# A change to a kernel

A Trainium2 kernel in Tile. Each change is traced through the code before it is run; then its result is given, and at the end why.

## The inputs

The reference program's inputs, by name, type and shape:

~~~text
x: float32 [2, 64, 256, 256]
L0_conv_img: float32 [2, 3, 512, 512]
L0_conv_w_pos: float32 [32, 64]
L0_conv_w_img: float32 [32, 3]
L0_conv_w_comp: float32 [64]
L1_conv_p1_in_w: float32 [256, 64]
L1_conv_p1_conv_w: float32 [128, 1, 4]
L1_conv_p1_conv_b: float32 [128]
L1_conv_p1_xproj_w: float32 [36, 128]
L1_conv_p1_dt_w: float32 [128, 4]
L1_conv_p1_dt_b: float32 [128]
L1_conv_p1_Alog: float32 [128, 16]
L1_conv_p1_D: float32 [128]
L1_conv_p1_out_w: float32 [64, 128]
L1_conv_p2_in_w: float32 [256, 64]
L1_conv_p2_conv_w: float32 [128, 1, 4]
L1_conv_p2_conv_b: float32 [128]
L1_conv_p2_xproj_w: float32 [36, 128]
L1_conv_p2_dt_w: float32 [128, 4]
L1_conv_p2_dt_b: float32 [128]
L1_conv_p2_Alog: float32 [128, 16]
L1_conv_p2_D: float32 [128]
L1_conv_p2_out_w: float32 [64, 128]
L1_conv_ln1_g: float32 [64]
L1_conv_ln1_b: float32 [64]
L1_conv_ln2_g: float32 [64]
L1_conv_ln2_b: float32 [64]
L2_conv_w_in: float32 [384, 64]
L2_conv_w_dw: float32 [384, 1, 3, 3]
L2_conv_fft_filter: float32 [384, 1, 1, 8, 5]
L2_conv_w_out: float32 [64, 192]
L3_conv_q_table: float32 [8, 8]
~~~

## The kernel

This version passes the check below. Parts that the changes do not touch are left out, as marked.

~~~python
import math
from contextlib import ExitStack
import numpy as np
import concourse.bass as bass
import concourse.tile as tile
from concourse import mybir
from concourse._compat import with_exitstack
F32 = mybir.dt.float32
BF16 = mybir.dt.bfloat16
AF = mybir.ActivationFunctionType
ALU = mybir.AluOpType
PSUM = bass.MemoryType.PSUM
DRAM = bass.MemoryType.DRAM
P = 128
C = 64
H = W = 256
HW = H * W
SUB = 512
NSUB = HW // SUB
DS = 16
RND = 1.5 * 2.0**23
def _resize_matrix(n_in, n_out):
    scale = n_in / n_out
    r = np.zeros((n_out, n_in))
    for o in range(n_out):
        w = np.maximum(0.0, 1.0 - np.abs(np.arange(n_in) - ((o + 0.5) * scale - 0.5)) / scale)
        r[o] = w / w.sum()
    return r
def _positions(n, d):
    div = np.exp(np.arange(0, d, 2, dtype=np.float32) * np.float32(-math.log(10000.0) / d))
    a = np.arange(n, dtype=np.float32)[None, :] * div[:, None]
    return np.stack([np.sin(a), np.cos(a)], axis=1).reshape(d, n)
def _fourier():
    basis, pick = [], []
    i, j = np.meshgrid(np.arange(8), np.arange(8), indexing="ij")
    for k2 in range(5):
        for k1 in range(8):
            edge = k2 in (0, 4)
            if edge and k1 > 4:
                continue
            angle = 2 * np.pi * ((k1 * i + k2 * j) % 8) / 8
            s = np.zeros((8, 5))
            if edge and k1 in (0, 4):
                s[k1, k2] = 1.0
                basis.append(np.cos(angle) / 8)
# ... lines 46 to 55 left out
def _dct():
    i, k = np.arange(8), np.arange(8)[:, None]
    d = np.cos(np.pi * (2 * i + 1) * k / 16) * np.where(k == 0, math.sqrt(1 / 8), math.sqrt(2 / 8))
    d = d.astype(np.float32).astype(np.float64)
    return np.einsum("ij,lk->iljk", d, d).reshape(64, 64)
def _two_patches(t, image_rows):
    m = np.zeros((2, 8, 8, 2, 8, 8))
    for p in range(2):
        m[p, :, :, p] = t.reshape(8, 8, 8, 8)
    m = m.transpose(0, 1, 2, 4, 3, 5)
    if image_rows:
        m = m.transpose(1, 0, 2, 3, 4, 5)
    return m.reshape(128, 128)
# ... lines 69 to 92 left out
class Kernel:
    def __init__(self, ctx, tc, a, out):
        self.tc, self.nc, self.a, self.out = tc, tc.nc, a, out
        self.const = ctx.enter_context(tc.tile_pool(name="const", bufs=1))
        self.dram = ctx.enter_context(tc.tile_pool(name="dram", bufs=1, space=DRAM))
        self.ident = self.load("c_ident")
        self.pair = self.load("c_pair")
        self.block = self.load("c_block")
    def load(self, name, pool=None):
        ap = self.a[name]
        t = (pool or self.const).tile(list(ap.shape), F32, name=f"t_{name}", tag=f"t_{name}")
        self.nc.sync.dma_start(t, ap)
        return t
    def load2(self, name, pool):
        ap = self.a[name]
        t = pool.tile([P, ap.shape[1]], F32, name=f"t_{name}", tag=f"t_{name}")
        for b in range(2):
            self.nc.sync.dma_start(t[b * C : (b + 1) * C], ap)
        return t
    def scratch(self, name, shape=(P, HW)):
        return self.dram.tile(list(shape), F32, name=name, tag=name)
    def new_stats(self, name):
        return self.const.tile([P, 132, 6], F32, name=name, tag="stats", bufs=2)
    def group_norm(self, name, stats, n):
        nc = self.nc
        with self.tc.tile_pool(name=f"gn_{name}", bufs=1) as pool, self.tc.tile_pool(
            name=f"gnp_{name}", bufs=1, space=PSUM
        ) as psum:
            mv = pool.tile([P, 2], F32, name="mv")
            nc.vector.bn_aggr(mv, stats[:, :n, :].rearrange("p n s -> p (n s)"))
            ps = psum.tile([P, 2], F32, name="gnps")
            nc.tensor.matmul(ps, self.pair, mv, start=True, stop=True)
            mg = pool.tile([P, 2], F32, name="mg")
            nc.vector.tensor_copy(mg, ps)
            d = pool.tile([P, 1], F32, name="d")
            nc.vector.tensor_sub(d, mv[:, 0:1], mg[:, 0:1])
            d2 = pool.tile([P, 1], F32, name="d2")
            nc.vector.tensor_mul(d2, d, d)
            ps2 = psum.tile([P, 1], F32, name="gnps2")
            nc.tensor.matmul(ps2, self.pair, d2, start=True, stop=True)
            var = pool.tile([P, 1], F32, name="var")
            nc.vector.scalar_tensor_tensor(var, mg[:, 1:2], 1e-5, ps2, ALU.add, ALU.add)
            half = pool.tile([P, 1], F32, name="half")
            nc.gpsimd.memset(half, -0.5)
            scale = self.const.tile([P, 1], F32, name=f"gns_{name}", tag=f"gns_{name}")
            nc.gpsimd.tensor_tensor(scale, var, half, ALU.pow)
            shift = self.const.tile([P, 1], F32, name=f"gnb_{name}", tag=f"gnb_{name}")
            nc.vector.scalar_tensor_tensor(shift, mg[:, 0:1], -1.0, scale, ALU.mult, ALU.mult)
        return scale, shift
    def affine_patches(self, pool, name, in_, coeffs, **kw):
        t = pool.tile([P, W // 16, P], F32, name=name, **kw)
        self.affine(
            t.rearrange("p g (i c) -> p i g c", c=16),
            in_.rearrange("p i (g c) -> p i g c", c=16),
            coeffs,
        )
        return t
    def affine(self, out, in_, coeffs):
        self.nc.scalar.activation(out, in_, AF.Identity, scale=coeffs[0], bias=coeffs[1])
    def input_stats(self, x):
# ... lines 153 to 155 left out
        with self.tc.tile_pool(name="in", bufs=3) as pool:
            for i in range(HW // n):
                t = pool.tile([P, n], F32, name="xin")
# ... lines 159 to 164 left out
    def resize(self, rimg):
        nc, a = self.nc, self.a
        with self.tc.tile_pool(name="rs", bufs=2) as pool, self.tc.tile_pool(
            name="rsp", bufs=2, space=PSUM
        ) as psum:
            rt = pool.tile([P, 4, 256], F32, name="rt", bufs=1)
            nc.sync.dma_start(rt, a["c_resize"].rearrange("(k p) n -> p k n", p=P))
            for i in range(6):
                src = pool.tile([P, 4, 512], F32, name="src")
                nc.sync.dma_start(src, a["img"][i].rearrange("(k p) w -> p k w", p=P))
                mid = pool.tile([P, 4, 256], F32, name="mid")
                for wt in range(4):
                    ps = psum.tile([P, 256], F32, name="rps")
# ... lines 178 to 182 left out
                dst = pool.tile([P, 2, 256], F32, name="dst")
                for ht in range(2):
                    ps = psum.tile([P, 256], F32, name="rps")
# ... lines 186 to 191 left out
    def layer0(self, x, y, coeffs):
        nc, tc, a = self.nc, self.tc, self.a
        R = 8
# ... lines 195 to 201 left out
        with ExitStack() as ctx:
            keep = ctx.enter_context(tc.tile_pool(name="l0k", bufs=1))
            pool = ctx.enter_context(tc.tile_pool(name="l0", bufs=2))
            pos = self.load("c_pos", keep)
            wc = self.load2("w_comp", keep)
            wcomp = keep.tile([P, P], F32, name="wcomp")
            nc.vector.tensor_scalar(wcomp, self.block, wc, None, ALU.mult)
            w_e = keep.tile([38, P], F32, name="w_e")
            w_y = keep.tile([32, P], F32, name="w_y")
# ... lines 211 to 216 left out
            by_row = keep.tile([P, H], F32, name="by_row")
            with tc.tile_pool(name="l0pr", bufs=1, space=PSUM) as psum:
                ps = psum.tile([P, H], F32, name="rowps")
                nc.tensor.matmul(ps, w_y, pos, start=True, stop=True)
                nc.vector.tensor_copy(by_row, ps)
            rts = [keep.tile([38, R, W], F32, name=f"rt{i}", tag=f"rt{i}") for i in range(2)]
            for t in rts:
                nc.vector.tensor_copy(t[0:32], pos.unsqueeze(1).to_broadcast([32, R, W]))
            gs = [keep.tile([P, R + 6, W + 4], F32, name=f"g{i}", tag=f"g{i}") for i in range(2)]
            es = [keep.tile([P, R + 6, W + 4], F32, name=f"e{i}", tag=f"e{i}") for i in range(2)]
            moved = {
                n: [
                    keep.tile([P, 2, W + 4], F32, name=f"mv{n}{i}", tag=f"mv{n}{i}")
# ... lines 230 to 236 left out
            p_l = ctx.enter_context(tc.tile_pool(name="l0pl", bufs=1, space=PSUM))
            p_e = ctx.enter_context(tc.tile_pool(name="l0pe", bufs=1, space=PSUM))
            p_f = ctx.enter_context(tc.tile_pool(name="l0pf", bufs=4, space=PSUM))
            p_s = ctx.enter_context(tc.tile_pool(name="l0ps", bufs=1, space=PSUM))
            p_o = ctx.enter_context(tc.tile_pool(name="l0po", bufs=1, space=PSUM))
            xt, fea, sq, pr, term = {}, {}, {}, {}, {}
            inner = slice(2, 2 + W)
            def load(k):
                if 0 <= k < nblk:
                    xt[k] = pool.tile([P, R, W], F32, name="xt", bufs=3)
                    nc.sync.dma_start(xt[k], xv[:, R * k : R * k + R])
                    nc.sync.dma_start(rts[k % 2][32:38], rv[:, R * k : R * k + R])
            def features(n):
                k, s = divmod(n, per)
                fea[n] = pool.tile([P, 2, W], F32, name="fea")
                self.affine(fea[n], xt[k][:, 2 * s : 2 * s + 2], coeffs)
            def embed(n):
                k, s = divmod(n, per)
                g, e = gs[k % 2], es[k % 2]
                rows = slice(4 + 2 * s, 6 + 2 * s)
                if s == 0 and k:
                    for t in (gs, es):
                        nc.scalar.copy(t[k % 2][:, 2:4], t[1 - k % 2][:, R + 2 : R + 4])
                pl = p_l.tile([P, 2, W], F32, name="pl")
                nc.tensor.matmul(pl, wcomp, fea[n], start=True, stop=True)
                pe = p_e.tile([P, 2, W], F32, name="pe")
                nc.tensor.matmul(
                    pe, w_e, rts[k % 2][:, 2 * s : 2 * s + 2], start=True, stop=True
                )
                sg = pool.tile([P, 2, W], F32, name="sg")
                nc.scalar.activation(sg, pl, AF.Sigmoid)
                for i in range(2):
                    r = 2 * n + i
                    nc.scalar.activation(
                        e[:, 4 + 2 * s + i, inner],
                        pe[:, i],
                        AF.Identity,
                        bias=by_row[:, r : r + 1],
# ... lines 275 to 278 left out
            def at(n):
                k, s = divmod(n, per)
                if s == per - 1 and k + 1 < nblk:
                    return gs[(k + 1) % 2], es[(k + 1) % 2], 2
                return gs[k % 2], es[k % 2], 4 + 2 * s
            def near(t, j, name):
                dy, dx = shift[name]
                return t[:, j + dy : j + dy + 2, 2 + dx : 2 + dx + W]
            def products(n):
                _, e, j = at(n)
                own = e[:, j : j + 2, inner]
                sq[n] = pool.tile([P, 2, W], F32, name="sq")
                nc.scalar.activation(sq[n], own, AF.Square)
                for name in "ABCD":
                    t = pool.tile([P, 2, W], F32, name="pr", bufs=8)
                    nc.gpsimd.tensor_tensor(t, own, near(e, j, name), ALU.mult)
                    pr[n, name] = t
            def score(t):
                pf = p_f.tile([P, 2, W], F32, name="pf")
                nc.tensor.matmul(pf, self.block, t, start=True, stop=True)
                return pf
            def mult(n, name, in_, pf):
                t = pool.tile([P, 2, W], F32, name="term", bufs=10)
                nc.vector.tensor_tensor(t, in_, pf, ALU.mult)
                term[n, name] = t
            def move(n, name, own, pf):
                t = moved[name][n % len(moved[name])]
                nc.vector.tensor_tensor(t[:, :, inner], own, pf, ALU.mult)
            def moved_to(n, name):
                dy, dx = shift[name]
                n -= dy // 2
                return moved[name][n % len(moved[name])][:, :, 2 - dx : 2 - dx + W]
            def add(eng, n, name, other):
                t = term[n, name]
                eng.tensor_add(t, t, other)
            load(0)
            load(1)
            E = mybir.EngineType
            with tc.manual_schedule(engines={E.PE, E.DVE, E.Activation, E.Pool, E.SP}):
                features(0)
                for t in range(nstep + 5):
                    if t and t % per == 0:
                        load(t // per + 1)
                    gated = embed(t) if t < nstep else None
# ... lines 323 to 326 left out
                    if 0 <= last < nstep:
                        acc = p_o.tile([P, 2, W], F32, name="acc")
# ... lines 329 to 331 left out
                    def out(name):
                        if acc is not None:
                            nc.tensor.matmul(
                                acc,
                                self.ident,
                                term.pop((last, name)),
                                start=name == "A",
                                stop=name == "D",
                            )
# ... lines 341 to 344 left out
                    if 0 <= n < nstep:
# ... lines 346 to 348 left out
                        part = p_s.tile([P, 2, W], F32, name="part")
# ... lines 350 to 365 left out
                    if acc is not None:
                        k, s = divmod(last, per)
                        yt = pool.tile([P, 2, W], F32, name="yt")
# ... lines 369 to 372 left out
    def load_turned(self, name, pool):
        ap = self.a[name]
        t = pool.tile(list(ap.shape), F32, name=f"t_{name}", tag=f"t_{name}")
        for i in range(4):
            self.nc.sync.dma_start(t[i::4], ap[32 * i : 32 * i + 32])
        return t
    def mamba_weights(self, m, keep):
        nc, a = self.nc, self.a
        w = {}
        with self.tc.tile_pool(name=f"mw{m}", bufs=1) as pool, self.tc.tile_pool(
            name=f"mwp{m}", bufs=1, space=PSUM
        ) as psum:
            def kept(name, shape, dt=F32):
                return keep.tile(shape, dt, name=f"{m}{name}", tag=f"{m}{name}")
# ... lines 387 to 389 left out
            taps = pool.tile([P, 4, P], F32, name=f"{m}taps")
            nc.sync.dma_start(taps, a[f"{m}conv_wT"].partition_broadcast(P))
            w["conv"] = kept("conv", [P, 4, P])
            def turned(t):
                return t.rearrange("p (i d) -> p d i", i=4)
            def straight(t):
                return t.rearrange("p (d i) -> p d i", i=4)
# ... lines 397 to 402 left out
            dt_in_t = pool.tile([4, P], F32, name=f"{m}dt_in")
            nc.vector.tensor_copy(straight(dt_in_t), turned(dt_in))
            ps = psum.tile([P, P], F32, name=f"{m}ps")
# ... lines 406 to 417 left out
            alog = pool.tile([P, 4, 4], F32, name=f"{m}alog")
# ... lines 419 to 423 left out
            ea = pool.tile([P, 4, 4], F32, name=f"{m}ea")
# ... lines 425 to 432 left out
            mo = pool.tile([P, 1], F32, name=f"{m}mo")
# ... lines 434 to 438 left out
    def softplus(self, out, in_, bias):
        self.nc.scalar.activation(out, in_, AF.Softplus, bias=bias)
    def layer1(self, x, y, coeffs):
        nc, tc, a = self.nc, self.tc, self.a
        T = SUB
        nch = HW // T
        stats = self.new_stats("stats_1")
        with ExitStack() as ctx:
            keep = ctx.enter_context(tc.tile_pool(name="l1k", bufs=1))
            ws = [self.mamba_weights(m, keep) for m in ("p1_", "p2_")]
            mean = keep.tile([P, P], F32, name="mean")
# ... lines 450 to 453 left out
            eps = keep.tile([P, 1], F32, name="eps")
            nc.vector.memset(eps, 1e-5)
            io = ctx.enter_context(tc.tile_pool(name="l1io", bufs=3))
            wide = ctx.enter_context(tc.tile_pool(name="l1w", bufs=3))
            pool = ctx.enter_context(tc.tile_pool(name="l1", bufs=2))
            states = ctx.enter_context(tc.tile_pool(name="l1s", bufs=2))
            spill = ctx.enter_context(tc.tile_pool(name="l1d", bufs=3, space=DRAM))
            p_mm = ctx.enter_context(tc.tile_pool(name="l1pm", bufs=3, space=PSUM))
            p_a = ctx.enter_context(tc.tile_pool(name="l1pa", bufs=3, space=PSUM))
            p_b = ctx.enter_context(tc.tile_pool(name="l1pb", bufs=1, space=PSUM))
            p_y = ctx.enter_context(tc.tile_pool(name="l1py", bufs=1, space=PSUM))
            state = {}
            for m in range(2):
                for b in range(2):
                    st = states.tile([P, 4, 4], F32, name=f"st{m}{b}", tag=f"st{m}{b}")
                    nc.vector.memset(st, 0.0)
                    state[m, b] = st
            def mm(out, lhsT, rhs, start=True, stop=True):
                nc.tensor.matmul(out, lhsT, rhs, start=start, stop=stop)
            xs, raw, last = {}, {}, [None, None]
            def padded(m, i):
                t = io.tile([P, T + 3], F32, name=f"xin{m}", tag=f"xin{m}")
                if i == 0:
                    nc.gpsimd.memset(t[:, 0:3], 0.0)
                else:
                    nc.scalar.copy(t[:, 0:3], last[m][:, T : T + 3])
                last[m] = xs[m, i] = t
                return t
            def load(i):
                if i < nch:
                    raw[i] = io.tile([P, T], F32, name="x1t", bufs=2)
                    nc.sync.dma_start(raw[i], x[:, i * T : (i + 1) * T])
            def front(m, i, t):
# ... lines 487 to 493 left out
                pv = [p_mm.tile([P, T], F32, name="mm") for _ in range(2)]
# ... lines 495 to 499 left out
                pr = [p_mm.tile([P, T], F32, name="mm")]
                mm(pr[0], w["res"][halves[0]], xin[halves[0], 3 : 3 + T])
                yield
                pr.append(p_a.tile([P, T], F32, name="da"))
                mm(pr[1], w["res"][halves[1]], xin[halves[1], 3 : 3 + T])
                u = pool.tile([P, 2, T], F32, name="u", bufs=3)
# ... lines 506 to 508 left out
                for b in range(2):
                    r = pool.tile([P, T], F32, name="res", bufs=8)
# ... lines 511 to 513 left out
                pd = [p_mm.tile([P, T], F32, name="mm") for _ in range(2)]
                for b in range(2):
                    mm(pd[b], w["dt"], u[:, b])
                pb = p_mm.tile([64, T], F32, name="mm")
# ... lines 518 to 520 left out
                delta = pool.tile([P, 2, T], F32, name="delta", bufs=1)
# ... lines 522 to 524 left out
                bc = pool.tile([64, T], F32, name="bc", bufs=3)
                nc.scalar.copy(bc, pb)
                du = pool.tile([P, 2, T], F32, name="du", bufs=1)
# ... lines 528 to 530 left out
                d_bc = spill.tile([2, 32, T], F32, name="d_bc")
                nc.sync.dma_start(d_bc.rearrange("b n t -> (b n) t"), bc)
                d_dl = spill.tile([2, P, T], F32, name="d_dl")
                nc.sync.dma_start(d_dl.rearrange("b c t -> c b t"), delta)
                yield
                d_dv = spill.tile([2, P, T], F32, name="d_dv")
# ... lines 537 to 539 left out
            def fetch(t, b):
                d_bc, d_dl, d_dv = t["spilt"]
                quads = [slice(32 * q, 32 * q + 32) for q in range(4)]
                for name, src in ("dl", d_dl), ("dv", d_dv):
                    s = t[name, b] = wide.tile([P, 4, T], F32, name=name)
                    for q in quads:
                        nc.sync.dma_start(s[q], src[b].rearrange("(d i) t -> d i t", i=4))
                c = t["cb", b] = wide.tile([P, 5, T], F32, name="cb")
# ... lines 548 to 554 left out
            def gate(t, b):
                r = t["res"][b]
                nc.vector.tensor_tensor(r, r, t.pop("py"), ALU.mult)
            def gate_first(t):
                r = t["res"][0]
                own_py = pool.tile([P, T], F32, name="own_py", bufs=1)
                nc.scalar.copy(own_py, t.pop("py"))
                nc.gpsimd.tensor_tensor(r, r, own_py, ALU.mult)
            def layer_norm(m, i, t):
                po = p_mm.tile([P, T], F32, name="mm")
# ... lines 565 to 567 left out
                sq = pool.tile([P, T], F32, name="lsq", bufs=1)
                nc.scalar.activation(sq, po, AF.Square)
                if m == 1:
                    own = io.tile([P, T], F32, name="x1r", bufs=1)
                    nc.sync.dma_start(own, x[:, i * T : (i + 1) * T])
                pq = p_mm.tile([P, T], F32, name="mm")
                mm(pq, mean, sq)
                own_po = pool.tile([P, T], F32, name="lpo", bufs=1)
# ... lines 576 to 582 left out
                out = padded(1, i)[:, 3:] if m == 0 else io.tile([P, T], F32, name="x2t", bufs=1)
# ... lines 584 to 593 left out
            FRONT = {(0, 1), (0, 3), (1, 3), (2, 3), (3, 3), (4, 3), (5, 1), (5, 3), (6, 0)}
            NORM, LATER = {(4, 4), (5, 3), (6, 3), (7, 1)}, {(0, 2), (2, 1)}
            def aside(n):
# ... lines 597 to 600 left out
                def d(b):
                    t["py"] = p_y.tile([P, T], F32, name="py")
                    mm(t["py"], ws[tasks[n][0]]["d"], t["u"][:, b], True, False)
                def at(g, k):
                    if (g, k) in LATER and n > 1:
                        next(ts[n - 1]["norm"], None)
                    if (g, k) == (6, 3):
                        gate_first(t)
                    if n and (g, k) in NORM:
                        next(t["norm"])
                    if (g, k) in FRONT:
                        next(ahead, None)
                    if g in (2, 6) and k == 3:
                        d(g // 4)
                    if g in (1, 5) and k == 3 and n + 1 < len(tasks):
                        fetch(ts[n + 1], g // 4)
                return at
# ... lines 618 to 621 left out
            E = mybir.EngineType
            with tc.manual_schedule(engines={E.PE, E.DVE, E.Activation, E.Pool, E.SP}):
# ... lines 624 to 628 left out
                def spread():
                    n, b, j = next(rows, (None, None, None))
                    if n is None:
                        return None
                    pb = p_b.tile([P, T], F32, name="pb")
                    rows_b = slice(32 * b, 32 * b + 32)
                    mm(pb, sel[rows_b, j], ts[n]["bc"][rows_b])
                    return pb
                def product(n, b, j):
                    t = ts[n]
                    h = pool.tile([P, 4, T], F32, name="h", bufs=5)
                    nc.gpsimd.tensor_tensor(
                        h,
                        t["dv", b],
                        t["cb", b][:, 0].unsqueeze(1).to_broadcast([P, 4, T]),
                        ALU.mult,
                    )
                    return h
                def direct_product(n, b, j):
                    nonlocal pb
                    h = pool.tile([P, 4, T], F32, name="h", bufs=5)
                    nc.vector.tensor_tensor(
                        h, ts[n]["dv", b], pb.unsqueeze(1).to_broadcast([P, 4, T]), ALU.mult
                    )
                    pb = spread()
                    return h
                pb, sums, rest = spread(), [], []
                ahead = {2: product(*groups[2]), 0: direct_product(*groups[0])}
                for g, (n, b, j) in enumerate(groups):
                    if b == j == 0:
                        beside = aside(n)
                    if j == 0:
                        st = states.tile([P, 4, 4], F32, name=f"st{tasks[n][0]}{b}")
                    t, m = ts[n], tasks[n][0]
                    h = ahead.pop(g)
                    for k in range(4):
                        if k == 2 and rest:
                            rest.pop()()
                        if b == 0 and j == k == 2 and n:
                            gate(ts[n - 1], 1)
                        beside(4 * b + j, k)
                        if k == 3 and len(sums) > 1:
                            sums.pop(0)()
                        if k == 3:
                            beside(4 * b + j, 4)
                        da = p_a.tile([P, T], F32, name="da")
                        nc.scalar.activation(
                            da, t["dl", b][:, k], AF.Exp, scale=ws[m]["a"][:, k, j : j + 1]
                        )
                        if k == 3 and g + 1 < len(groups) and j != 1:
                            ahead[g + 1] = direct_product(*groups[g + 1])
                        nc.vector.tensor_tensor_scan(
                            h[:, k], da, h[:, k], state[m, b][:, j, k : k + 1], ALU.mult, ALU.add
                        )
                    def behind(g=g, t=t, b=b, j=j, h=h, st=st):
                        nc.scalar.copy(st[:, j], h[:, :, T - 1])
                        c = t["cb", b][:, 1 + j].unsqueeze(1).to_broadcast([P, 4, T])
                        nc.gpsimd.tensor_tensor(h, h, c, ALU.mult)
                        if g + 3 < len(groups) and j == 3:
                            ahead[g + 3] = product(*groups[g + 3])
                    rest.append(behind)
                    def add_up(t=t, h=h, j=j):
                        for k in range(4):
                            mm(t["py"][32 * k : 32 * k + 32], quad, h[:, k], False, j == 3)
# ... lines 693 to 703 left out
    def layer2(self, x, y, coeffs):
        nc, tc, a = self.nc, self.tc, self.a
        HID = 192
# ... lines 707 to 716 left out
        }
        nstrip = H // 8
        with ExitStack() as ctx:
            keep = ctx.enter_context(tc.tile_pool(name="l2k", bufs=1))
            fwd, inv = self.load("c_fwd", keep), self.load("c_inv", keep)
            w_in = self.load2("w_inT", keep)
            feff = keep.tile([P, 2 * HID], F32, name="feff")
            diag = keep.tile([P, 9, P], F32, name="diag")
            with tc.tile_pool(name="l2w", bufs=1) as pool, tc.tile_pool(
                name="l2wp", bufs=1, space=PSUM
            ) as psum:
                pick, filt = self.load("c_pick", pool), self.load("filterT", pool)
                ps = psum.tile([P, 2 * HID], F32, name="fps")
# ... lines 730 to 732 left out
            for name, (c0, n, batches) in blocks.items():
                t = keep.tile([P, 9], F32, name=f"tap_{name}", tag=f"tap_{name}")
# ... lines 735 to 741 left out
            w_full = keep.tile([P, C], F32, name="w_full")
            nc.sync.dma_start(w_full, a["w_outT"][0:128])
            w_both = keep.tile([P, P], F32, name="w_both")
# ... lines 745 to 748 left out
            pool = ctx.enter_context(tc.tile_pool(name="l2", bufs=2))
            zpool = ctx.enter_context(tc.tile_pool(name="l2z", bufs=6))
            p_f = ctx.enter_context(tc.tile_pool(name="l2pf", bufs=2, space=PSUM))
            p_z = ctx.enter_context(tc.tile_pool(name="l2pz", bufs=2, space=PSUM))
            p_c = ctx.enter_context(tc.tile_pool(name="l2pc", bufs=1, space=PSUM))
            p_a = ctx.enter_context(tc.tile_pool(name="l2pa", bufs=1, space=PSUM))
            p_o = ctx.enter_context(tc.tile_pool(name="l2po", bufs=1, space=PSUM))
# ... lines 756 to 758 left out
            def load_half(n):
                s, h = divmod(n, 2)
                t = pool.tile([P, 8, P], F32, name="x2s")
                nc.sync.dma_start(t, xv[:, 8 * s : 8 * s + 8, P * h : P * h + P])
                x_half[n] = t
            def norm(t):
                xn = pool.tile([P, 4, P], F32, name="xn2", bufs=1)
                at = slice(64 * (t % 2), 64 * (t % 2) + 64)
                self.affine(
                    xn.rearrange("p g (i c) -> p i g c", c=16),
                    x_half[t // 2][:, :, at].rearrange("p i (g c) -> p i g c", c=16),
                    coeffs,
                )
                x_n[t] = xn
            def turn(t):
                pt = p_o.tile([P, 4, P], F32, name="po2")
                for g in range(4):
                    nc.tensor.transpose(pt[:, g], x_n[t][:, g], self.ident)
                xT = pool.tile([P, 4, P], F32, name="xT", bufs=1)
                nc.scalar.copy(xT, pt)
                x_T[t] = xT
            def fourier(t):
                pf = p_o.tile([P, 4, P], F32, name="po2")
                for g in range(4):
                    nc.tensor.matmul(pf[:, g], x_T[t][:, g], fwd, start=True, stop=True)
                xf = pool.tile([P, 4, P], F32, name="xf")
                nc.scalar.copy(xf, pf)
                x_f[t] = xf
            def hidden(t, g):
                ph = []
                for b in range(2):
                    half = slice(C * b, C * b + C)
                    p = p_f.tile([P, 2 * HID], F32, name="f")
                    nc.tensor.matmul(p, x_f[t][half, g], w_in[half], start=True, stop=True)
                    ph.append(p)
                return ph
            def scaled(t, g, ph, between):
                for b in range(2):
                    if b:
                        between()
                    o = pool.tile([P, 2 * HID], F32, name="gf", bufs=8)
                    nc.vector.tensor_tensor(o, feff, ph[b], ALU.mult)
                    gf[t, g, b] = o
            pairs = (("a1", "a2"), ("a0", "b2"), ("b1", "b0"))
            place = {name: (p, e) for p in range(3) for e, name in enumerate(pairs[p])}
            def frame(s):
                for p in range(3):
                    z[s, p] = zpool.tile([P, 2, 10, W + 2], F32, name="z")
            def image(u, p):
                t, e = divmod(u, 2)
                s, q = divmod(t, 4)
                pz = p_z.tile([P, 2, 8, 32], F32, name="pz")
                for k, name in enumerate(pairs[p]):
                    c0, n, batches = blocks[name]
                    for g in range(2):
                        for i, b in enumerate(batches):
                            nc.tensor.matmul(
                                pz[i * n : (i + 1) * n, k, :, 16 * g : 16 * g + 16],
                                gf[t, 2 * e + g, b][:, c0 : c0 + n],
                                inv,
                                start=True,
                                stop=True,
                            )
                c = 1 + 64 * q + 32 * e
                nc.scalar.copy(z[s, p][:, :, 2:10, c : c + 32], pz)
            def edges(s):
                for p in range(3):
                    t = z[s, p]
                    if s == 0:
                        nc.gpsimd.memset(t[:, :, 0:2], 0.0)
                    else:
                        nc.gpsimd.tensor_copy(t[:, :, 0:2], z[s - 1, p][:, :, 8:10])
                    if s < nstrip:
                        nc.gpsimd.memset(t[:, :, 2:10, 0 : W + 2 : W + 1], 0.0)
                    else:
                        nc.gpsimd.memset(t[:, :, 2], 0.0)
            def near(s, name, m0, r, k):
                dy, dx = k // 3, k % 3
                p, e = place[name]
                return z[s, p][:, e, m0 + dy : m0 + dy + r, dx : dx + W]
            def taps_of(eng, s, name, m0, r, first, last):
                box = {}
                def step(k):
                    w = taps[name][:, k : k + 1]
                    if k == 0:
                        box["t"] = first()
                        eng.tensor_scalar(box["t"], near(s, name, m0, r, 0), w, None, ALU.mult)
                        return
                    out = last(box["t"]) if k == 8 else box["t"]
                    eng.scalar_tensor_tensor(
                        out, near(s, name, m0, r, k), w, box["t"], ALU.mult, ALU.add
                    )
                return [lambda k=k: step(k) for k in range(9)], box
            def new_gl(s, h, i, r):
                t = pool.tile([P, 4, W], F32, name="gl", bufs=6)
                gl[s, h, i] = t
                return t[:, :r]
            def new_acc(r):
                return p_a.tile([P, 4, W], F32, name="acc")[:, :r]
            def gelu(t):
                nc.scalar.activation(t, t, AF.Gelu)
            late = []
            def flush():
                while late:
                    gelu(late.pop(0))
            def gate_pool(s, h, i, r=4):
                name, out = f"a{i}", []
                def step(m, n, k):
                    if k == 2:
                        flush()
                    w = taps[name][:, k : k + 1]
                    if m == k == 0:
                        new_gl(s, h, i, r)
                    acc = gl[s, h, i][:, m : m + n]
                    prod = acc
                    if k:
                        prod = pool.tile([P, 2, W], F32, name="prod", bufs=3)[:, :n]
                    nc.scalar.activation(
                        prod, near(s, name, 4 * h + m, n, k), AF.Copy, scale=w
                    )
                    if k:
                        nc.gpsimd.tensor_add(acc, acc, prod)
                    if k == 8:
                        late.append(acc)
                for m in range(0, r, 2):
                    for k in range(9):
                        out.append(lambda m=m, k=k: step(m, min(2, r - m), k))
                return out
            def gate_dve(s, h, i, r=4):
                ops, box = taps_of(
                    nc.vector,
                    s,
                    f"a{i}",
                    4 * h,
                    r,
                    lambda: new_acc(r),
                    lambda t: new_gl(s, h, i, r),
                )
                return ops[:8] + [lambda: (ops[8](), gelu(gl[s, h, i][:, :r]))]
            def value_dve(s, h, i, r=4):
                ops, box = taps_of(
                    nc.vector, s, f"b{i}", 4 * h, r, lambda: new_acc(r), lambda t: t
                )
                def gate():
                    t = gl[s, h, i][:, :r]
                    nc.vector.tensor_tensor(t, t, box["t"], ALU.mult)
                return ops + [gate]
            def value_late(s, h, i):
                box = {}
                def last(_):
                    box["v"] = pool.tile([P, 4, W], F32, name="value", bufs=1)
                    return box["v"]
                ops, _ = taps_of(nc.vector, s, f"b{i}", 4 * h, 4, lambda: new_acc(4), last)
                return ops, lambda: nc.gpsimd.tensor_tensor(
                    gl[s, h, i], gl[s, h, i], box["v"], ALU.mult
                )
            def gate_pe(s, h, i, r=4):
                out = []
                for m in range(0, r, 2):
                    n = min(2, r - m)
                    box = {}
                    def step(k, m=m, n=n, box=box):
                        if k == 0:
                            if m == 0:
                                new_gl(s, h, i, r)
                            box["t"] = p_c.tile([P, 2, W], F32, name="pcv")[:, :n]
                        nc.tensor.matmul(
                            box["t"],
                            diag[:, k],
                            near(s, f"a{i}", 4 * h + m, n, k),
                            start=k == 0,
                            stop=k == 8,
                        )
                        if k == 8:
                            nc.scalar.activation(gl[s, h, i][:, m : m + n], box["t"], AF.Gelu)
                    out += [lambda k=k, step=step: step(k) for k in range(9)]
                return out
            def rows(s, h, e):
                lo = 8 * s - 1 + 4 * h + 2 * e
                return max(lo, 0), min(lo + 2, H), max(lo, 0) - lo
            def reload(s, h, e):
                lo, hi, off = rows(s, h, e)
                t = pool.tile([P, 2, W], F32, name="xr", bufs=3)
                nc.sync.dma_start(t[:, off : off + hi - lo], xv[:, lo:hi])
                xres[s, h, e] = t
            def project(s, h, e):
                lo, hi, off = rows(s, h, e)
                po = p_o.tile([P, 2, W], F32, name="po2")
                r = off + hi - lo
                for b in range(2):
                    nc.tensor.matmul(
                        po[C * b : C * b + C, :r],
                        w_full,
                        gl[s, h, b][:, 2 * e : 2 * e + r],
                        start=True,
                        stop=False,
                    )
                nc.tensor.matmul(
                    po[:, :r], w_both, gl[s, h, 2][:, 2 * e : 2 * e + r], start=False, stop=True
                )
                return po
            count = [0]
            def finish(s, h, e, po):
                lo, hi, off = rows(s, h, e)
                at = slice(off, off + hi - lo)
                yt = xres.pop((s, h, e))[:, at]
                nc.vector.tensor_add(yt, yt, po[:, at])
                nc.vector.bn_stats(stats[:, count[0], :], yt.rearrange("p r w -> p (r w)"))
                count[0] += 1
                nc.sync.dma_start(yv[:, lo:hi], yt)
            def quota(n, i, parts):
                return n * (i + 1) // parts - n * i // parts
            E = mybir.EngineType
            with tc.manual_schedule(engines={E.PE, E.DVE, E.Activation, E.Pool, E.SP}):
                frame(0)
                edges(0)
                load_half(0)
                load_half(1)
                norm(0)
                turn(0)
                fourier(0)
                n_u = 8 * nstrip
                dve, pe, gps = [], [], []
                for u in range(n_u + 12):
                    t, odd = divmod(u, 2)
                    front = u < n_u
                    v = u - 9
                    s, j = divmod(v, 8)
                    if j == 0 and 0 <= s < nstrip:
                        dve, gps, gates = [], [], []
                        for h in range(2):
                            ops, late_gate = value_late(s, h, 2)
                            gates.append(late_gate)
                            dve += ops + value_dve(s, h, 1) + value_dve(s, h, 0)
                            gps += gate_pool(s, h, 1) + gate_pool(s, h, 2)
                        pe = gate_pe(s, 0, 0) + gate_pe(s, 1, 0)
                        n_pe = len(pe)
                        n_dve, n_gps = len(dve), len(gps)
                    if front:
                        if u % 4 == 2 and u // 4 + 2 < 2 * nstrip:
                            load_half(u // 4 + 2)
                        if not odd and t + 1 < 4 * nstrip:
                            norm(t + 1)
                    if u % 8 == 1 and 0 < u - 1 < n_u:
                        frame(u // 8)
                    out = None
                    if 0 <= v:
                        hv, part = divmod(v - 4, 4)
                        if 0 <= hv < 2 * nstrip and part in (0, 1):
                            reload(*divmod(hv, 2), part)
                        hv, part = divmod(v - 5, 4)
                        if 0 <= hv < 2 * nstrip and part in (0, 1):
                            out = (*divmod(hv, 2), part)
                    for g in range(2):
                        i = 2 * j + g
                        left = quota(n_dve, i, 16) if 0 <= v and dve else 0
                        if front:
                            ph = hidden(t, 2 * odd + g)
                        soon = min(2, left)
                        for _ in range(soon):
                            dve.pop(0)()
                        if front:
                            more = left > soon
                            scaled(t, 2 * odd + g, ph, lambda: dve.pop(0)() if more else None)
                            soon += more
                        if out and g == 1 and not odd:
                            finish(*out, po)
                        if out and g == odd:
                            po = project(*out)
                        images = ((0, 1), (2,))[g] if 0 < u <= n_u else ()
                        taps_pe = quota(n_pe, i, 14) if i < 14 and 0 <= v and pe else 0
                        if i == 8 and 0 <= s < nstrip:
                            gates.pop(0)()
                        for n in range(4):
                            if n < len(images):
                                image(u - 1, images[n])
                            if n < taps_pe:
                                pe.pop(0)()
                            if i < 14 and 0 <= v and gps:
                                for _ in range(quota(n_gps, 4 * i + n, 56)):
                                    gps.pop(0)()
                            if n == 1 and g == 0 and odd and front and t + 1 < 4 * nstrip:
                                fourier(t + 1)
                        for _ in range(left - soon):
                            dve.pop(0)()
                        if i == 14:
                            flush()
                            if 0 <= s < nstrip:
                                gates.pop(0)()
                                if s + 1 == nstrip:
                                    frame(nstrip)
                                edges(s + 1)
                        if out and g == 1 and odd:
                            finish(*out, po)
                        if g == 1 and not odd and front and t + 1 < 4 * nstrip:
                            turn(t + 1)
                assert not (dve or pe or gps)
                s = nstrip
                reload(s, 0, 0)
                for op in gate_pool(s, 0, 1, 1) + gate_pe(s, 0, 0, 1) + gate_dve(s, 0, 2, 1):
                    op()
                flush()
                for i in (2, 1, 0):
                    for op in value_dve(s, 0, i, 1):
                        op()
                finish(s, 0, 0, project(s, 0, 0))
        return self.group_norm("l3", stats, count[0])
    def layer3(self, x, y, coeffs):
        nc, tc, a = self.nc, self.tc, self.a
        xv = x.rearrange("p (h w) -> p h w", w=W)
        yv = y.rearrange("p (h w) -> p h w", w=W)
        with ExitStack() as ctx:
            keep = ctx.enter_context(tc.tile_pool(name="l3k", bufs=1))
            dct = self.load("c_dct", keep)
            q = keep.tile([P, 8, 1, 8], F32, name="q")
            nc.sync.dma_start(
                q.rearrange("p i o l -> p (i o l)"), a["q_table"].partition_broadcast(P)
            )
            nc.vector.reciprocal(q, q)
            rq = keep.tile([P, 8, 8, 8], F32, name="rq")
            nc.vector.tensor_copy(rq, q.to_broadcast([P, 8, 8, 8]))
            rq = rq.rearrange("p i n l -> p i (n l)")
            pool = ctx.enter_context(tc.tile_pool(name="l3", bufs=2))
            p_t = ctx.enter_context(tc.tile_pool(name="l3p", bufs=3, space=PSUM))
            for s in range(H // 8):
                rows = slice(8 * s, 8 * s + 8)
                xt = pool.tile([P, 8, W], F32, name="x3s", bufs=3)
                nc.sync.dma_start(xt, xv[:, rows])
                xn = self.affine_patches(pool, "xn3", xt, coeffs)
                v = pool.tile([P, 8, W], F32, name="v3")
                for k in range(4):
                    pt = p_t.tile([P, 4, P], F32, name="pt3")
                    for g in range(4):
                        nc.tensor.transpose(pt[:, g], xn[:, 4 * k + g], self.ident)
                    xT = pool.tile([P, 4, P], F32, name="xT3")
                    nc.scalar.copy(xT, pt)
                    pd = p_t.tile([P, 8, 64], F32, name="pd3")
                    for g in range(4):
                        nc.tensor.matmul(
                            pd[:, :, 16 * g : 16 * g + 16], xT[:, g], dct, start=True, stop=True
                        )
                    nc.vector.tensor_tensor(v[:, :, 64 * k : 64 * k + 64], rq, pd, ALU.mult)
                nc.vector.tensor_scalar(v, v, 127.0, -128.0, ALU.min, ALU.max)
                nc.vector.tensor_scalar(v, v, RND, RND, ALU.add, ALU.subtract)
                yt = pool.tile([P, 8, W], F32, name="y3s")
                nc.gpsimd.tensor_add(yt, v, xt)
                nc.sync.dma_start(yv[:, rows], yt)
    def run(self):
        x = self.a["x"]
        coeffs = self.input_stats(x)
        layers = (self.layer0, self.layer1, self.layer2, self.layer3)
        for i, layer in enumerate(layers):
            y = self.out if i == 3 else self.scratch(f"y{i}")
            coeffs = layer(x, y, coeffs)
            x = y
@with_exitstack
def tile_kernel(ctx: ExitStack, tc: tile.TileContext, a, out):
    Kernel(ctx, tc, a, out).run()
def _layout(i):
    a = {
        "x": i["x"].reshape(P, HW),
        "img": i["L0_conv_img"].reshape(6, 512, 512),
        "w_posT": i["L0_conv_w_pos"].T,
        "w_imgT": i["L0_conv_w_img"].T,
        "w_comp": i["L0_conv_w_comp"].reshape(C, 1),
        "w_inT": i["L2_conv_w_in"].T,
        "w_dw": i["L2_conv_w_dw"].reshape(384, 9),
        "filterT": i["L2_conv_fft_filter"].reshape(384, 40).T,
        "w_outT": i["L2_conv_w_out"].T,
        "q_table": i["L3_conv_q_table"].reshape(64),
    }
    for m in ("p1_", "p2_"):
        w = {k[len("L1_conv_") + 3 :]: v for k, v in i.items() if k.startswith(f"L1_conv_{m}")}
        a[f"{m}in_wT"] = w["in_w"].T
        a[f"{m}conv_wT"] = w["conv_w"].reshape(128, 4).T
        a[f"{m}conv_b"] = w["conv_b"].reshape(128, 1)
        a[f"{m}xproj_dt"] = w["xproj_w"][:4]
        a[f"{m}xproj_bcT"] = w["xproj_w"][4:].T
        a[f"{m}dt_wT"] = w["dt_w"].T
        a[f"{m}dt_b"] = w["dt_b"].reshape(128, 1)
        a[f"{m}Alog"] = w["Alog"]
        a[f"{m}D"] = w["D"].reshape(128, 1)
        a[f"{m}out_wT"] = w["out_w"].T
    for n in ("ln1_g", "ln1_b", "ln2_g", "ln2_b"):
        a[n] = i[f"L1_conv_{n}"].reshape(C, 1)
    return {**a, **_constants()}
def kernel(**inputs):
    import concourse.bacc as _bacc
    from concourse.bass_utils import run_bass_kernel_spmd as _run
    nc = _bacc.Bacc("TRN2", target_bir_lowering=False, num_devices=1)
    arrays, aps = {}, {}
    for name, v in _layout({k: np.asarray(v) for k, v in inputs.items()}).items():
        v = np.ascontiguousarray(v)
        arrays[f"in_{name}"] = v
        aps[name] = nc.dram_tensor(
            f"in_{name}", v.shape, mybir.dt.from_np(v.dtype), kind="ExternalInput"
        ).ap()
    out = nc.dram_tensor("out", (P, HW), F32, kind="ExternalOutput").ap()
    with tile.TileContext(nc) as tc:
        tile_kernel(tc, aps, out)
    r = _run(nc, [arrays], core_ids=[0])
    return r.results[0]["out"].reshape(2, C, H, W)
~~~

## The check

Each version is built for the chip and then run in the instruction-level simulator with its race detector on. The run must end, and the outputs must be finite and agree with the reference within bounds. A version can fail by a data race, a semaphore race, a deadlock, NaN or inf, wrong values, a read of memory that it has not written, or a refusal by the build. The simulator fills memory that was never written with NaN and refuses most reads of bytes that still belong to an earlier tile. Tile gives a tile its slot at its first write; tiles of one tag take their slots in the order in which the code first writes them, while other ready work may be reordered; a deadlock over slots is found when the kernel is built. The race detector takes semaphore waits and drains, with what follows from them, as order. Queue order serves between TensorE's matmuls and transposes, except in the row-tile case below; on another engine it does not order a compute instruction's write after an earlier compute instruction's read, whatever the distance. It also counts as data races, when nothing orders them, two engines on one PSUM bank and 32-partition quadrant, reads included; two matmuls from different row tiles of one tiling mode into one bank and quadrant; and two Pool instructions in which different Q7 cores both read or both write the same 16 partitions, the cores being counted from each operand's start partition. A wait on an engine's compute instruction covers its earlier compute instructions. Most reads of SBUF or PSUM bytes last written under another tensor's name are refused, padding included.

## Change 1, to the kernel above

~~~diff
--- before.py
+++ after.py
@@ -994,6 +994,13 @@
                         pe = gate_pe(s, 0, 0) + gate_pe(s, 1, 0)
                         n_pe = len(pe)
                         n_dve, n_gps = len(dve), len(gps)
+                    if j == 0 and s == nstrip:
+                        for op in gate_pool(s, 0, 1, 1) + gate_pe(s, 0, 0, 1) + gate_dve(s, 0, 2, 1):
+                            op()
+                        flush()
+                        for i in (2, 1, 0):
+                            for op in value_dve(s, 0, i, 1):
+                                op()
                     if front:
                         if u % 4 == 2 and u // 4 + 2 < 2 * nstrip:
                             load_half(u // 4 + 2)
@@ -1055,12 +1062,6 @@
                 assert not (dve or pe or gps)
                 s = nstrip
                 reload(s, 0, 0)
-                for op in gate_pool(s, 0, 1, 1) + gate_pe(s, 0, 0, 1) + gate_dve(s, 0, 2, 1):
-                    op()
-                flush()
-                for i in (2, 1, 0):
-                    for op in value_dve(s, 0, i, 1):
-                        op()
                 finish(s, 0, 0, project(s, 0, 0))
         return self.group_norm("l3", stats, count[0])
     def layer3(self, x, y, coeffs):
~~~

### Trace

1. Hunks.
 - Hunk 1 adds a block in layer2's loop, under `if j == 0 and s == nstrip`. It issues the one-row tail: `gate_pool(s, 0, 1, 1)`, `gate_pe(s, 0, 0, 1)`, `gate_dve(s, 0, 2, 1)`, `flush()` and three `value_dve`. Tags touched: `gl` (6), `prod` (3), PSUM `pcv` (1), PSUM `acc` (1). It reads z[32, p] and assigns `op` and `i`.
 - Hunk 2 removes the same lines after the loop. `reload(s, 0, 0)` and `finish(s, 0, 0, project(s, 0, 0))` stay.

2. When does the block run? nstrip = 256 // 8 = 32, n_u = 256, and u runs 0..267 with v = u - 9. First trips: v = -9 gives s = -2, and v = -1 gives s = -1, j = 7; no match. At v = 0, s = 0 and the ordinary strip block runs. A middle trip, v = 128, has s = 16. The match is v = 256 (u = 265), with s = 32 and j = 0. v = 257 and 258 have j = 1 and 2. The block runs exactly once.

3. Are the inputs z[32, p] written by then? `frame(nstrip)` and `edges(s + 1)` run at i == 14 with s = 31, so j = 7 and v = 255, one trip earlier. `edges(32)` copies rows 0:2 from z[31, p] rows 8:10 at full width and clears row 2 with `memset(t[:, :, 2], 0.0)`. With r = 1 and m0 = 0, `near` reads rows dy = 0, 1, 2 and columns dx..dx+255, at most 257 of 258. Every byte is written under that z tile's name. The source rows come from `image(u - 1, p)`, last issued at u = 256, and the side columns from `edges(31)`. All come earlier in the code.

4. Does any strip-31 work remain queued in the lists? `quota(n_dve, i, 16)` sums to n_dve by i = 15 at v = 255; the gps and pe lists end at i = 13; `gates.pop(0)()` runs at i = 8 and i = 14. `late` is emptied by the `flush()` at i == 14. At v = 256, then, dve, pe, gps, gates and late are all empty. The block calls its ops directly without refilling the lists, so `left` is 0, `taps_pe` is 0, and the final assert holds.

5. Can the new `gl` tiles take slots that strip 31 still needs? This is the real change: projections of strip 31, half 1 are still to come.
 - Out at v follows `divmod(v - 5, 4)`. v = 256 gives (62, 3), none. v = 257 gives (63, 0), so project(31, 1, 0). v = 258 gives (63, 1), so project(31, 1, 1). Both read gl[31, 1, 0..2].
 - Half 0 is hv = 62, parts 0 and 1: v = 253 and 254. Those projections precede the block.
 - First writes in strip 31: the pool gates hold 72 ops over 56 parts, so gl(31,0,1) is at op 0 (i = 0), gl(31,0,2) at op 18 (i = 3), gl(31,1,1) at op 36 (i = 7) and gl(31,1,2) at op 54 (i = 10). The PE gates hold 36 ops over 14; the running totals are 2, 5, 7, 10, so op 8, the Gelu that first writes gl(31,0,0), falls at i = 3. Op 26, for gl(31,1,0), falls at i = 10 (totals 25, then 28).
 - The three oldest are therefore exactly half 0. The block first writes gl(32,0,1), gl(32,0,0) and gl(32,0,2): three tiles. Six slots hold three live half-1 tiles and three new ones. No seventh is requested.

6. Could those slot waits form a cycle under the fixed engine orders? The first Activation write of gl(32,0,1) waits for project(31,0,*) on PE, issued at v = 253 and 254. Those need gl(31,0,*), finished by then: the DVE values come in list order, with half 0 first, and the half-0 late gate is at i = 8, v = 252. All these waits point backwards. PE then runs the nine tail matmuls ahead of project(31,1,0). They need z[32], `diag` and a free `pcv`, whose last reader is strip 31's Gelu. Nothing in the tail waits for project(31,1,*) or its `finish`. No cycle.

7. PSUM. `acc` has one buffer of [P, 4, W], 4 KiB or two banks. In the tail, gate_dve takes it, then each value_dve in turn. Each earlier tile's last use is already issued on DVE: gate_dve's k = 8 read, or the multiply in `gate`. `pcv` is one bank, written by PE and then read by one Gelu, a true dependency for which Tile makes the wait. `po2` is not touched by the block. Strip 31's last two po2 tiles and the tail's one follow each other by project and finish as before. The banks of `acc`, `pcv` and `po2` are distinct: 2 + 2 + 1 + 2 + 1 = 8 for p_f, p_z, p_c, p_a, p_o, unchanged.

8. Is the accumulation group disturbed? gate_pe issues k = 0..8 with `start=k == 0` and `stop=k == 8` into `pcv` in one run inside the `for op` loop. The Trainium skill's PSUM page says the first matmul clears the bits of its bank and quadrants; no other group shares that bank.

9. Order inside the tail. gate_pool's k == 2 `flush()` finds late empty; k = 8 appends the gl(32,0,1) row; the following `flush()` applies Gelu; only then does value_dve for i = 1 multiply. For i = 0 and i = 2 the Gelu is issued by the gates themselves. This is the removed block's order, and the values are the same.

10. Names. Does the block's `for i in (2, 1, 0)` harm later code? Afterwards the g loop sets `i = 2 * j + g` before any use. The closures take s, h, i as function arguments, so rebinding the outer i changes nothing; taps_of binds k=k, and its `near` uses its own s. `t` and `odd` are set before the block and not rebound by it, and `out` is set later. `front` is false, so `hidden` and `scaled` are skipped.

11. The remaining tail. After the loop `reload(32, 0, 0)` gives row 255, off = 0. `xr` has three buffers: (31,1,0), (31,1,1), (32,0,0). project reads `gl[32, 0, b][:, 0:1]`, precisely the row written, r = 1. The gl dictionary keys are distinct, so the two intervening projections do not replace them. `count[0]` advances in the same order as before.

12. Engine rules. `prod` rotates three buffers with an Activation writer and a Pool reader, all in SBUF. Pool touches no PSUM operand here: `acc` in gate_pool is the SBUF gl slice, despite its name. The two engines' accesses to gl rows carry data dependencies, and Tile supplies those waits. The tail is moved among neighbours that share none of its bytes: the residual loads, project and finish of strip 31, half 1.

13. Weighing. The riskiest access is the earlier first write of the three gl(32,0,*) tiles while gl(31,1,*) awaits projection. It is closed by `bufs=6` with half 0 projected at v = 253 and 254. The second risk, z[32], is closed by `edges(s + 1)` at i == 14 of v = 255. No fault was found; the forecast is a pass.

Verdict before the run: it passes the check (chance of passing: 95 in 100).

### Result

The version passed the check.

## Why change 1 passed

A near version deadlocked:

~~~text
DeadlockException: Deadlock detected!
Tile pcv_102178 (needed by I-102179, InstMatmult from kernel.py::925) is waiting for a slot of tag 'pcv' (without tag= or offset=, a tile's tag is its name) of pool 'l2pc' (bufs=1); all of that tag's slots are held by pcv_102089.
Tile gl_102163 (needed by I-102164, InstTensorScalarPtr from kernel.py::848) is waiting for a slot of tag 'gl' (without tag= or offset=, a tile's tag is its name) of pool 'l2' (bufs=6); all of that tag's slots are held by gl_101837, gl_101840, gl_101934, gl_101997, gl_102027, gl_102115.
If the tiles on a line above must be live at the same time, raise bufs= for their tag or give some of them another tag.
[cut]
~~~

From that version to this one:

~~~diff
--- before.py
+++ after.py
@@ -993,14 +993,13 @@
                             gps += gate_pool(s, h, 1) + gate_pool(s, h, 2)
                         pe = gate_pe(s, 0, 0) + gate_pe(s, 1, 0)
-                        if s + 1 == nstrip:
-                            frame(nstrip)
-                            edges(nstrip)
-                            dve += gate_dve(nstrip, 0, 2, 1)
-                            for i in (2, 1, 0):
-                                dve += value_dve(nstrip, 0, i, 1)
-                            gps += gate_pool(nstrip, 0, 1, 1)
-                            pe += gate_pe(nstrip, 0, 0, 1)
                         n_pe = len(pe)
                         n_dve, n_gps = len(dve), len(gps)
+                    if j == 0 and s == nstrip:
+                        for op in gate_pool(s, 0, 1, 1) + gate_pe(s, 0, 0, 1) + gate_dve(s, 0, 2, 1):
+                            op()
+                        flush()
+                        for i in (2, 1, 0):
+                            for op in value_dve(s, 0, i, 1):
+                                op()
                     if front:
                         if u % 4 == 2 and u // 4 + 2 < 2 * nstrip:
@@ -1054,6 +1053,7 @@
                             if 0 <= s < nstrip:
                                 gates.pop(0)()
-                                if s + 1 < nstrip:
-                                    edges(s + 1)
+                                if s + 1 == nstrip:
+                                    frame(nstrip)
+                                edges(s + 1)
                         if out and g == 1 and odd:
                             finish(*out, po)
~~~

The easiest break is slot reuse in `gl`, `bufs=6`. Strip 31 fills all six slots, and a seventh tile needs both half-0 projections done. The new block runs at v = 256, after `project(31, 0, 0)` at v = 253 and `project(31, 0, 1)` at v = 254. `if j == 0 and s == nstrip` keeps every wait pointing backwards.

The near version appended the tail to strip 31's lists. `dve` then held 58 + 39 = 97 ops, and `gate_dve`'s ninth, op 66, fell at i = 11, v = 253 (quota totals 66, then 72). It is popped before `finish(31, 0, 0)` on DVE. It needs a half-0 slot, which waits for `project(31, 0, 1)`. That needs the one `po2` slot, freed by the `finish` behind it: a cycle.

The message names this first write, an `InstTensorScalarPtr` needing gl_102163 with six tiles holding the slots. That they are strip 31's six is likely. The `pcv` line follows, likely: the gate's Gelu on Activation sits ahead of the Gelu that frees pcv_102089, while PE wants pcv_102178 (op 36, also i = 11).

The deciding rule comes from the message and the check: a tile waits for a slot at its first write, and slots are finite. The loop code supplies the order.

The trace in hindsight. The forecast was right. Step 5 decided it: the recount gives first writes at i = 0, 3, 7, 10 for the pool gates and i = 3, 10 for the PE gates, so half 0 owns the oldest three slots. Step 6 closed the cycle question, though it did not mention that `po2` has one slot freed by `finish` on DVE, the link that closed the near version's cycle. Its need for `diag` rested partly on left-out lines. The pass settles the doubts on slots, z[32] and the single `acc` and `pcv` buffers in the simulator; no chip run is shown.

To carry over. When work is moved earlier into a software-pipelined loop under fixed engine order, count the first writes of each tag against `bufs`, and check that the release of the oldest slot does not depend on an instruction queued behind the new write, including through a one-slot PSUM tag.
